# A change to a kernel

A Trainium2 kernel in raw Bass. Each change is traced through the code before it is run; then its result is given, and at the end why.

## The inputs

From the reference program:

~~~python
kernel_name = 'mk_vit_tower_d1_tok_img512_r4_0ab9c4'
~~~

The reference program's inputs, by name, type and shape:

~~~text
x: float32 [128, 3, 224, 224]
L0_tok_W: float32 [128, 2352]
L0_tok_b: float32 [128]
L0_tok_class_token: float32 [1, 128]
L0_tok_pos_embed: float32 [65, 128]
L0_attn_W_c: float32 [256, 128]
L0_ffn_ln_in_g: float32 [128]
L0_ffn_ln_in_b: float32 [128]
L0_ffn_router_w: float32 [128, 16]
L0_ffn_router_b: float32 [16]
L0_ffn_ew1: float32 [16, 128, 512]
L0_ffn_eb1: float32 [16, 512]
L0_ffn_ew2: float32 [16, 512, 128]
L0_ffn_eb2: float32 [16, 128]
L0_ffn_sw1: float32 [128, 256]
L0_ffn_sb1: float32 [256]
L0_ffn_sw2: float32 [256, 128]
L0_ffn_sb2: float32 [128]
L0_ffn_ff_ln_g: float32 [128]
L0_ffn_ff_ln_b: float32 [128]
L0_ffn_ff_w1: float32 [128, 512]
L0_ffn_ff_b1: float32 [512]
L0_ffn_ff_w2: float32 [512, 128]
L0_ffn_ff_b2: float32 [128]
~~~

## The kernel

This version passes the check below. Parts that the changes do not touch are left out, as marked.

~~~python
from contextlib import ExitStack
import numpy as np
import concourse.bass as bass
from concourse import mybir
F32 = mybir.dt.float32
F32R = mybir.dt.float32r
BF16 = mybir.dt.bfloat16
U32 = mybir.dt.uint32
I32 = mybir.dt.int32
ALU = mybir.AluOpType
ACT = mybir.ActivationFunctionType
AX = mybir.AxisListType
P = 128
D = 128
BATCH, CH, IMG, PATCH = 128, 3, 224, 28
NP = IMG // PATCH
SEQ = NP * NP
KROWS = CH * PATCH
PATCH_TILES = BATCH * SEQ // P
TILES = PATCH_TILES + 1
GT = 4
GTOK = GT * P
GIMG = GTOK // SEQ
GROUPS = PATCH_TILES // GT
TOKENS = TILES * P
E, DH, DS = 16, 512, 256
EC, SC = DH // P, DS // P
TOPK = 2
TEMP = 0.7
SHARED = 0.25
EPS = 1e-5
EROWS = 256
EH = EROWS // P
CAP = -(-TOKENS // EROWS) * EROWS + EROWS
UNITS_DYN = (TOKENS * TOPK + E * (P - 1)) // P - E
SINGLES = E - 1
PAIRS = (UNITS_DYN - SINGLES) // EH
assert SINGLES + EH * PAIRS == UNITS_DYN
SLOTS = []
for _i in range(PAIRS):
    SLOTS.append((EH, _i))
    if _i % 4 == 1 and _i < PAIRS - 2 or _i == PAIRS - 2:
        SLOTS.append((1, sum(1 for h, _ in SLOTS if h == 1)))
assert len(SLOTS) == PAIRS + SINGLES
HALF = [1] * E + [h for h, _ in SLOTS]
# ... lines 46 to 52 stand in the diff
BLOCKS = ((0, 32), (32, 64), (64, KROWS))
EXTRA = PATCH - MAIN
W_TILES = -(-MAIN // 4)
FOURTH = 96
DVE_GAPS = [(0, 0), (0, 2), (0, 4), (1, 4), (1, 6), (1, 0), (1, 2)]
POOL_GAPS = [(0, 1), (0, 3), (0, 5), (0, 6), (0, 7), (1, 3), (1, 5), (1, 7), (1, 1)]
assert MAIN == len(BLOCKS) * EXTRA and MAIN % 4 == 1
QUADS = MAIN // 4
UNITS = QUADS + 1
HALVES = 2
HTOK, HIMG = GTOK // HALVES, GIMG // HALVES
N_LOADS = 18
FILL, EARLY = 7, 12
FIRST_HT = 6
SP_TAILS = 12
assert EARLY % 2 == 0 and EARLY + 4 == GROUPS
SH_ORDER = list(range(GROUPS + 1))
C_ID, C_MASK, C_CLS, C_KEEP, C_IOTA, C_PREF, C_BASE, C_TILE = 0, 128, 192, 193, 194, 210, 338, 354
C_TOK, C_NONE = C_TILE + 1, C_TILE + 1 + TILES
C_CAP = C_NONE + 2
C_SLOT = C_CAP + 2 * EH
S_PAIR, S_ODD, S_TIMES, S_LESS, S_ADD = range(C_SLOT, C_SLOT + 5)
C_END = C_SLOT + 5
ZW = D + 2
V_EB1, V_EB2 = 0, E * EC
V_SB1 = V_EB2 + E
V_SB2 = V_SB1 + SC
V_FB1 = V_SB2 + 1
# ... lines 81 to 83 left out
def constants():
    c = np.zeros((P, C_END), np.float32)
    c[:, C_ID:C_ID + P] = np.eye(P)
    row = np.arange(P) % SEQ
    c[:, C_MASK:C_MASK + SEQ] = np.arange(SEQ)[None] < row[:, None]
    c[:, C_MASK + SEQ - 1] = 1
    c[:, C_CLS] = row == SEQ - 1
    c[:, C_KEEP] = row != SEQ - 1
# ... lines 92 to 98 left out
    c[:, C_CAP:C_CAP + 2 * EH] = TOPK * TOKENS + np.arange(P)[:, None] * 2 * EH + np.arange(2 * EH)[None]
    for t, (h, i) in enumerate(SLOTS):
        c[t, C_SLOT:C_END] = (i, SINGLES + i, 1, 0, P) if h == EH else (PAIRS + i // EH, i, EH, EH * PAIRS, P + i % EH * P)
    return c
def build(nc, consts, x, tok_w, tok_b, cls_tok, pos, w_c, ln_g, ln_b, r_w, r_b, ew1, eb1, ew2, eb2,
          sw1, sb1, sw2, sb2, f_g, f_b, fw1, fb1, fw2, fb2, out):
    with ExitStack() as ctx:
        def sb(name, shape, dt=F32):
            return ctx.enter_context(nc.sbuf_tensor(name, shape, dt))
        def sem(name):
            return ctx.enter_context(nc.semaphore(name))
        def dram(name, shape, dt=F32):
            return nc.dram_tensor(name, shape, dt, kind="Internal").ap()
        z_rows = dram("z_rows", [ZROWS, ZW])
# ... lines 113 to 116 left out
        ident = cst[:, C_ID:C_ID + P]
# ... lines 118 to 125 left out
        fbq = sb("fbq", [P, D])
# ... lines 127 to 131 left out
        ejb = sb("ejb", [P, EXPERT_TILES])
        w_all = sb("w_all", [P, TILES * TOPK])
        base = sb("base", [P, E])
        XCOLS = GIMG * NP * IMG
# ... lines 136 to 148 left out
        W = EC * P
        sw1_t = carve(DS)
        sw2_t = carve(SC * D).rearrange("p (c d) -> p c d", c=SC)
        ht3 = [carve(GTOK) for _ in range(2)]
# ... lines 153 to 156 left out
        W1_LOW = (XCOLS - w1_at) // W
        w2b = [carve(W).rearrange("p (c d) -> p c d", c=EC) for _ in range(4)]
        ehT = [carve(EC * EROWS).rearrange("p (c r) -> p c r", c=EC) for _ in range(2)]
        h2T = [carve(EROWS) for _ in range(2)]
# ... lines 161 to 164 left out
        shs = [carve(SC * GTOK).rearrange("p (c r) -> p c r", c=SC) for _ in range(2)]
        zin = [carve(EH * ZW).rearrange("p (h d) -> p h d", h=EH) for _ in range(4)]
        yout = [carve(EH * D).rearrange("p (h d) -> p h d", h=EH) for _ in range(2)]
        fw1_t = sb("fw1_t", [P, DH])[:, :]
        fw2_t = sb("fw2_t", [P, EC * D])[:, :].rearrange("p (c d) -> p c d", c=EC)
        carved[0] = w1_at
        moe = [carve(GT * D).rearrange("p (t d) -> p t d", t=GT) for _ in range(2)]
# ... lines 172 to 174 left out
        gat = [carve(GT * TOPK * D).rearrange("p (t k d) -> p t k d", t=GT, k=TOPK) for _ in range(2)]
# ... lines 176 to 200 left out
        z = [sb(f"z{u}", [P, GT, ZW]) for u in range(2)]
# ... lines 202 to 231 left out
        dsti = [sb(f"dsti{u}", [P, EH], U32) for u in range(2)]
        dstf = sb("dstf", [P, EXPERT_TILES * EH])
# ... lines 234 to 252 left out
        ejc = sb("ejc", [1, EXPERT_TILES], I32)
        rowj = sb("rowj", [1, EXPERT_TILES], I32)
        tail = sb("tail", [1, E], I32)
        zeros = sb("zeros", [P, EH * ZW])
        zsrc = zeros[:, :].rearrange("p (h d) -> p h d", h=EH)
        bank = [ctx.enter_context(nc.psum_tensor(f"bank{i}", [P, 512], F32)) for i in range(8)]
        def tiles_of(b, w=D):
            return bank[b][:, 0:GT * w].rearrange("p (t d) -> p t d", t=GT)
        pa = bank[0]
        t1, t2, s_ps, t3 = tiles_of(2), bank[3], tiles_of(4), bank[4]
        v_ps, w_ps, t5 = bank[5], bank[3], bank[3]
        SHU_BANK, SHD_BANK = (1, 6), (0, 2)
        TIN_BANK, TEJ_BANK = 7, 0
        H2_STEP = 3
        l_ps = bank[7][:, P:P + GT * E].rearrange("p (t e) -> p t e", t=GT)
        p_ps = bank[7][:, 0:(GT + 1) * E].rearrange("p (t e) -> p t e", t=GT + 1)
# ... lines 269 to 271 left out
        cls_var, cls_rstd, xcls_ready = sem("cls_var"), sem("cls_rstd"), sem("xcls_ready")
        setup_t, wp_t = sem("setup_t"), sem("wp_t")
        cols_ready, xclsT_ready = sem("cols_ready"), sem("xclsT_ready")
        xact_ready, block_moved, xunit_used = sem("xact_ready"), sem("block_moved"), sem("xunit_used")
        gap_zeroed_dve, gap_zeroed_pool = sem("gap_zeroed_dve"), sem("gap_zeroed_pool")
        wp_ready = sem("wp_ready")
        x_loaded = [[sem(f"x_loaded{k}{u}") for u in range(HALVES)] for k in range(2)]
        hF_ready, t1_done, h_ready = sem("hF_ready"), sem("t1_done"), sem("h_ready")
        var1_ready, rstd1_ready, xh_ready = sem("var1_ready"), sem("rstd1_ready"), sem("xh_ready")
        t2_done, xT_ready, s_done, smax_ready = sem("t2_done"), sem("xT_ready"), sem("s_done"), sem("smax_ready")
        e_ready, a_ready, t3_done, aT_ready = sem("e_ready"), sem("a_ready"), sem("t3_done"), sem("aT_ready")
        v_done, vw_ready, w_done, th_ready = sem("v_done"), sem("vw_ready"), sem("w_done"), sem("th_ready")
        var2_ready, rstd2_ready, z_ready = sem("var2_ready"), sem("rstd2_ready"), sem("z_ready")
        r_ready, t5_done, hT_ready, l_done = sem("r_ready"), sem("t5_done"), sem("hT_ready"), sem("l_done")
        rs_ready = sem("rs_ready")
        gate_ready, gexp_ready, m2_ready, p_done, pos_ready = (
            sem("gate_ready"), sem("gexp_ready"), sem("m2_ready"), sem("p_done"), sem("pos_ready"))
        dve_step = sem("dve_step")
        r_free, hT_free = sem("r_free"), sem("hT_free")
        z_free = [sem(f"z_free{u}") for u in range(2)]
        tab_step, tab_ready, spare_zeroed = sem("tab_step"), sem("tab_ready"), sem("spare_zeroed")
        tails_first, tails_zeroed = sem("tails_first"), sem("tails_zeroed")
        tail_ready, ejb_done, ejt_ready, tej_done = sem("tail_ready"), sem("ejb_done"), sem("ejt_ready"), sem("tej_done")
        w1_loaded = [sem(f"w1_loaded{u}") for u in range(FIRST)]
        w1_low, w1_high, w1f_ready = sem("w1_low"), sem("w1_high"), sem("w1f_ready")
        w2_loaded = [sem(f"w2_loaded{u}") for u in range(4)]
        zin_loaded = [sem(f"zin_loaded{u}") for u in range(4)]
        tin_done, h2T_ready, up_done, eh_ready = sem("tin_done"), sem("h2T_ready"), sem("up_done"), sem("eh_ready")
# ... lines 300 to 306 stand in the diff
        sh_loaded, sw_high, sw_parts = sem("sh_loaded"), sem("sw_high"), sem("sw_parts")
        shu_done, shu_used, shr_ready = sem("shu_done"), sem("shu_used"), sem("shr_ready")
        gat_loaded = [sem(f"gat_loaded{u}") for u in range(2)]
        fw_parts, h4l_ready, mix0_done = sem("fw_parts"), sem("h4l_ready"), sem("mix0_done")
        hth_ready, htl_ready = sem("hth_ready"), sem("htl_ready")
        u_done, u_used = sem("u_done"), sem("u_used")
        shd_done, mix_done = sem("shd_done"), sem("mix_done")
        var4_ready, rstd4_ready, nmr_ready, z4_ready, tz_done, h4T_ready = (
            sem("var4_ready"), sem("rstd4_ready"), sem("nmr_ready"), sem("z4_ready"), sem("tz_done"), sem("h4T_ready"))
        ffd_done, res_ready, out_ready, out_stored = (
            sem("ffd_done"), sem("res_ready"), sem("out_ready"), sem("out_stored"))
        wait_carried = sem("wait_carried")
        dve_step3 = sem("dve_step3")
        A_STEPS, R_STEPS = 7, 16
        FF_BANK = (0, 1, 2, 3)
        FFD_BANK = (4, 7)
        DVE_STEPS, DVE_STEPS3 = A_STEPS + R_STEPS, 2
        def bc(ap, shape):
            return ap.to_broadcast(shape)
        def groups(eng, first, last, body):
            assert (last - first) % 2 == 0
            with eng.Fori(0, (last - first) // 2) as i:
                for j in range(first, first + 2):
                    body(i * 2 + j, j % 2, i + j // 2)
        def one(body, g):
            body(g, g % 2, g // 2)
        def plain(eng):
            eng.sem_inc(wait_carried, 1)
        def sh_tiles(i):
            return GT if SH_ORDER[i] < GROUPS else 1
        def ht_in(i):
            w = sh_tiles(i) * P
            return r_res[:, i * GTOK:i * GTOK + w] if i < EARLY else ht3[i % 2][:, 0:w]
# ... lines 340 to 346 stand in the diff
            return sum(1 for h in HALF[E:j + 1] if h == 1)
        def col(n):
            return cols[:, n:n + 1]
        def half(k, u):
            return xb[k].rearrange("p (u t x) -> p u t x", u=HALVES, x=PATCH)[:, u]
        def block_parts(k, u, n):
            lo, hi = BLOCKS[n]
            buf = half(k, u)
            hi = lo + P - FOURTH
            return buf[FOURTH:P, :, n * EXTRA:(n + 1) * EXTRA], buf[lo:hi, :, MAIN:PATCH]
        def zero_gap(eng, g, b, done):
            w = XCOLS // GIMG
            eng.memset(xb[g][2 * 32:FOURTH, b * w:(b + 1) * w], 0.0).then_inc(done, 1)
        def units_before(g, u):
            return g * (HALVES * UNITS) + u * UNITS
        def row_numbers(eng, src):
            return nc.values_load_multi_w_load_instructions(src, engines=[eng.engine], min_val=0, max_val=ZROWS - EROWS)[1]
        def zero_tails(eng, lo, hi):
            eng.wait_ge(tail_ready, 1)
            for n in range(lo, hi, 4):
                for row in row_numbers(eng, tail[0:1, n:n + 4]):
                    eng.dma_start(z_rows[bass.ds(row, EROWS)].rearrange("(p h) d -> p h d", p=P), zsrc)\
                       .then_inc(tails_first if n < FIRST else tails_zeroed, 16)
        block = ctx.enter_context(nc.Block())
        @block.sync
        def _(sp):
            def load_x(g, k, u):
                for b in range(u * HIMG, (u + 1) * HIMG):
# ... lines 375 to 378 left out
                    dst = xb[k][0:KROWS].rearrange("p (b n w) -> p b n w", b=GIMG, n=NP)[:, b]
                    for c in range(CH):
                        src = x[bass.ds(g * GIMG + b, 1), c].rearrange("o (n y) w -> y (o n) w", y=PATCH)
                        sp.dma_start(dst[c:KROWS:CH], src).then_inc(x_loaded[k][u], 16)
# ... lines 383 to 385 left out
            def stores(r, k, h, nt=GT):
                tile = r * GT - GT if nt == GT else PATCH_TILES
                sp.wait_ge(hT_ready, r + 1)
                sp.dma_start(ht_dram[:, bass.ds(tile, nt)],
                             hT[:, 0:nt * P].rearrange("p (t c) -> p t c", t=nt)).then_inc(hT_free, 16)
                sp.wait_ge(r_ready, r + 1)
                sp.dma_start(r_dram[:, bass.ds(tile, nt)], rr[:, 0:nt]).then_inc(r_free, 16)
# ... lines 393 to 406 left out
                one(step, g)
            def load_ht(i):
                q, nt = SH_ORDER[i], sh_tiles(i)
                sp.wait_ge(hT_free, 16 * (q + 2) if nt == GT else 16)
                if i >= EARLY + 2:
                    sp.wait_ge(htl_ready, i - 1)
                sp.dma_start(ht_in(i).rearrange("p (t c) -> p t c", t=nt),
                             ht_dram[:, q * GT:q * GT + nt]).then_inc(ht_loaded[i], 16)
            sp.wait_ge(xact_ready, units_before(GROUPS - 1, 0))
            for dst, src in ((sw1_t, sw1), (sw2_t, sw2.rearrange("(c p) d -> p c d", p=P)),
                             (sbq[:, :], sb2.partition_broadcast(P))):
                sp.dma_start(dst, src).then_inc(sh_loaded, 16)
            def load_w1(e, done):
                sp.dma_start(w1all[:, e * W:(e + 1) * W], ew1[e]).then_inc(done, 16)
            for i in range(FIRST_HT):
                load_ht(i)
            for e in range(FIRST):
                load_w1(e, w1_loaded[e])
            one(stores, GROUPS - 3)
            sp.wait_ge(memset_done, 1)
            for i in range(FIRST_HT, EARLY):
                load_ht(i)
            for e in range(FIRST, W1_LOW):
                load_w1(e, w1_low)
            one(stores, GROUPS - 2)
            sp.wait_ge(xact_ready, units_before(GROUPS, 0))
            for j in range(4):
# ... lines 434 to 439 stand in the diff
            def second_weight(j):
                ex = j if j < E else sp.value_load(ejc[0:1, j:j + 1], min_val=0, max_val=E - 1)
                sp.wait_ge(down_done, j - 3)
                sp.dma_start(w2b[j % 4], ew2[bass.ds(ex, 1)].rearrange("o (c p) d -> p (o c) d", p=P))\
# ... lines 444 to 460 stand in the diff
                for dst, src in ((fw1_t, fw1), (fw2_t, fw2.rearrange("(c p) d -> p c d", p=P)),
                                 (fbq[:, :], fb2.partition_broadcast(P))):
                    sp.dma_start(dst, src).then_inc(w3_loaded, 16)
                load_ht(EARLY)
# ... lines 465 to 471 stand in the diff
                g = (j - R_FROM) // 4
                if j % 4 == 0 and 0 <= g < GROUPS:
                    sp.dma_start(r_res[:, g * GTOK:(g + 1) * GTOK].rearrange("p (t d) -> p t d", t=GT),
                                 r_dram[:, g * GT:(g + 1) * GT]).then_inc(r_loaded, 16)
                if j % 4 == 0 and g == GROUPS:
# ... lines 477 to 483 stand in the diff
            res3 = r_res.rearrange("p (t d) -> p t d", d=D)
            def store_out(q):
                sp.wait_ge(out_ready, q + 2)
                for i in range(2):
                    sp.dma_start(images[bass.ds(q, 1), i, 1:SEQ + 1].rearrange("o s t d -> (o s) t d"),
                                 res3[i * SEQ:(i + 1) * SEQ, bass.ds(q * GT, GT)]).then_inc(out_stored, 16)
            def store_cls():
                sp.wait_ge(out_ready, GROUPS + 2)
                sp.dma_start(out[:, 0], res3[:, PATCH_TILES]).then_inc(out_stored, 16)
            def load_gat(q, k, nt=GT):
                if not (isinstance(q, int) and q < 2):
                    sp.wait_ge(mix_done, q - 1)
                src = y_tok[0:TOPK * TOKENS].rearrange("(p t k) d -> p t (k d)", p=P, k=TOPK)
                sp.dma_start(gat[k][:, 0:nt].rearrange("p t k d -> p t (k d)"), src[:, bass.ds(q * GT, nt)])\
                  .then_inc(gat_loaded[k], 16)
            def step3(q, k, h):
                load_gat(q + 5, 1 - k)
                store_out(q)
            for i in range(EARLY + 2, GROUPS + 1):
                load_ht(i)
            for k in range(2):
                sp.wait_ge(y_free[k], stores_to(EXPERT_TILES - 2 + k))
            for q in range(2):
                load_gat(q, q)
            for q in range(2, 5):
                load_gat(q, q % 2)
            step3(0, 0, 0)
# ... lines 511 to 517 left out
        def _(act):
            loads = [(vecs[V_EB1:V_EB2], eb1.rearrange("e (c p) -> (e c) p", p=P)),
                     (vecs[V_EB2:V_SB1], eb2), (vecs[V_SB1:V_SB2], sb1.rearrange("(c p) -> c p", p=P)),
                     (vecs[V_SB2:V_FB1], sb2.unsqueeze(0)), (vecs[V_FB1:V_FB2], fb1.rearrange("(c p) -> c p", p=P)),
                     (vecs[V_FB2:V_LG], fb2.unsqueeze(0)), (vecs[V_LG:V_LB], ln_g.unsqueeze(0)),
                     (vecs[V_LB:V_FG], ln_b.unsqueeze(0)), (vecs[V_FG:V_FB], f_g.unsqueeze(0)),
                     (vecs[V_FB:V_TB], f_b.unsqueeze(0)), (vecs[V_TB:V_END], tok_b.unsqueeze(0)),
                     (pos_t[0:SEQ], pos[1:SEQ + 1]), (pos_t[SEQ:P], pos[1:SEQ + 1]),
                     (hcls[:, :], cls_tok[0].partition_broadcast(P)), (pos0, pos[0].partition_broadcast(P)),
                     (wc[:, :, :], w_c.rearrange("(k f) o -> f k o", k=2)), (rw[:, :], r_w),
                     (rb[:, :], r_b.partition_broadcast(P))]
            assert len(loads) == N_LOADS
            for dst, src in loads:
                act.dma_start(dst, src).then_inc(ld_const, 16)
# ... lines 532 to 535 left out
            for b in range(W_TILES):
                n = min(4, MAIN - 4 * b)
                act.wait_ge(wp_t, b + 1)
                act.activation(wp[:, 4 * b:4 * b + n].rearrange("p x h -> p (x h)"), bank[b][:, 0:n * P], ACT.Copy)\
                   .then_inc(wp_ready, 1)
            def copy_units(g, k, lo, hi):
                for n in range(lo, hi):
# ... lines 543 to 548 left out
                    src = half(k, u)
                    if i < QUADS:
                        ins = act.activation(xquad[i].rearrange("p q t j -> p t q j"),
                                             src[:, :, 4 * i:4 * i + 4].rearrange("p t (q j) -> p t q j", j=2), ACT.Copy)
                    else:
                        ins = act.activation(xlast[:, :], src[:, :, MAIN - 1], ACT.Copy)
# ... lines 555 to 597 left out
            def sh_silu(i):
                w = sh_tiles(i) * P
                for c in range(SC):
# ... lines 601 to 603 left out
                    act.activation(shs[i % 2][:, c, 0:w], bank[SHU_BANK[c]][:, 0:w], ACT.Silu, bias=col(V_SB1 + c))\
# ... lines 605 to 651 left out
            act.activation(cols[:, :], bank[7][:, 0:V_END], ACT.Copy).then_inc(cols_ready, 1)
            act.wait_ge(setup_t, 2)
            act.activation(xclsT, bank[7][:, P:2 * P], ACT.Copy).then_inc(xclsT_ready, 1)
            act.activation(xs[:, :, SEQ - 1], bank[7][:, P:P + GIMG], ACT.Copy)
# ... lines 656 to 682 left out
            def take_in(j):
                if j >= 2 and HALF[j - 2] == EH:
                    act.wait_ge(h2l_ready, pairs_to(j - 2))
                elif j >= 2:
                    act.wait_ge(up_done, (j - 1) * EC)
                act.wait_ge(tin_done, j + 1)
                w = HALF[j] * P
                act.activation(h2T[j % 2][:, 0:w], bank[TIN_BANK][:, 0:w], ACT.Identity, scale=col(V_LG), bias=col(V_LB))\
                   .then_inc(h2T_ready, 1)
            def silus(j):
                if j + 1 < EXPERT_TILES:
                    take_in(j + 1)
                ex = j if j < E else act.value_load(ejc[0:1, j:j + 1], min_val=0, max_val=E - 1)
                w = HALF[j] * P
                for c in range(EC):
# ... lines 698 to 700 left out
                    act.activation(ehT[j % 2][:, c, 0:w], bank[1 + c][:, 0:w], ACT.Silu, bias=cols[:, bass.ds(ex * EC + c, 1)])\
# ... lines 702 to 706 left out
            for j in range(EXPERT_TILES):
# ... lines 708 to 710 left out
            def silu3(n, b, dst, bias, w):
                act.wait_ge(u_done, n + 1)
                act.activation(dst[:, 0:w], bank[b][:, 0:w], ACT.Silu, bias=bias).then_inc(u_used, 1)
            def z_in(q, nt=GT):
                act.wait_ge(tz_done, q + 1)
                act.activation(h4T[:, 0:nt * P], bank[5][:, 0:nt * P], ACT.Identity, scale=col(V_FG), bias=col(V_FB))
                act.activation(h4h[:, 0:nt * P], bank[5][:, 0:nt * P], ACT.Identity, scale=col(V_FG), bias=col(V_FB))\
# ... lines 718 to 747 left out
        def _(pool):
# ... lines 749 to 755 left out
            def rstd(var_ready, n, dst, var, ready):
                pool.wait_ge(var_ready, n)
                pool.tensor_tensor(dst, var, neghalf[:, 0:var.shape[1]], ALU.pow).then_inc(ready, 1)
            pool.wait_ge(memset_done, 1)
            for u in range(2):
                at = SPARE_AT + u * EROWS
                pool.dma_start(z_rows[at:at + EROWS].rearrange("(p h) d -> p h d", p=P), zsrc).then_inc(z_free[u], 16)
            rstd(cls_var, 1, rstd1[:, 0:1], var1[:, 0:1], cls_rstd)
            def scatter(r, k, nt=GT, first=0):
# ... lines 765 to 767 left out
                for t in range(first, nt):
                    for s in range(TOPK):
                        n = t * TOPK + s
                        pool.indirect_dma_start(z_rows, bass.IndirectOffsetOnAxis(posg[k][:, n:n + 1], 0),
# ... lines 772 to 786 left out
            def store_y(j):
                pool.wait_ge(yout_ready, j + 1)
                plain(pool)
                if j < E:
                    u, i = quarter(j)
                    pool.indirect_dma_start(y_tok, bass.IndirectOffsetOnAxis(dsti[u][:, i:i + 1], 0),
                                            yout[u][:, i], None).then_inc(y_quarter[j % 4], 16)
                    return
                for i in range(HALF[j]):
                    pool.indirect_dma_start(y_tok, bass.IndirectOffsetOnAxis(dsti[j % 2][:, i:i + 1], 0),
                                            yout[j % 2][:, i], None).then_inc(y_free[j % 2], 16)
            for j in range(EXPERT_TILES):
                store_y(j)
            def norms3(q, k, h, nt=GT):
# ... lines 801 to 804 left out
                res = r_res[:, bass.ds(q * GTOK, nt * D)].rearrange("p (t d) -> p t d", t=nt)
# ... lines 806 to 811 left out
        def _(dve):
            def move_block(g, k, h, u, n):
                if n == 0:
                    dve.wait_ge(x_loaded[k][u], h * (16 * HIMG * CH) + 16 * HIMG * CH)
                dst, src = block_parts(k, u, n)
                dve.tensor_copy(dst, src).then_inc(block_moved, 1)
# ... lines 818 to 829 left out
            dve.tensor_copy(zsrc[:, :, D:ZW], bc(cst[:, C_NONE:C_NONE + 2].unsqueeze(1), [P, EH, 2])).then_inc(memset_done, 1)
# ... lines 831 to 833 left out
            for j, (lo, hi) in enumerate(BLOCKS):
                for c in range(CH):
                    first = lo + (c - lo) % CH
                    rows = len(range(first, hi, CH))
                    y = (first - c) // CH
                    at = FOURTH + first - lo
                    dve.tensor_copy(wlaid[:, at:at + CH * (rows - 1) + 1:CH, j * EXTRA:(j + 1) * EXTRA],
                                    wnat[:, c, y:y + rows, MAIN:PATCH]).then_inc(w_laid, 1)
# ... lines 842 to 859 left out
            link(dve.tensor_copy(ejb[:, 0:E], iota))
# ... lines 861 to 874 left out
            def stats(src, nt, st, mv, link, settle):
                for t in range(nt):
                    ins = dve.bn_stats(st[:, t], src(t))
# ... lines 878 to 882 left out
            def normalise(dst, src, mv, scale, nt):
                for t in range(nt):
                    ins = dve.tensor_scalar(dst[:, t, 0:D], src[:, t], mv[:, t, 0:1], scale[:, t:t + 1],
                                            ALU.subtract, ALU.mult)
                return ins
            mask3 = bc(mask.unsqueeze(1), [P, GT, SEQ])
# ... lines 889 to 903 left out
            def sh_rows(i):
# ... lines 905 to 908 left out
                dve.tensor_tensor(sh_res[:, q * GTOK:q * GTOK + nt * D].rearrange("p (t d) -> p t d", t=nt),
                                  tiles_of(SHD_BANK[i % 2])[:, 0:nt], bc(sbq[:, :].unsqueeze(1), [P, nt, D]), ALU.add)\
                   .then_inc(shr_ready, 1)
            def body(r, k, h_, nt=GT, attn=True, ahead=2, lead=False, fill=False):
# ... lines 913 to 928 left out
                if attn:
                    dve.wait_ge(t1_done, r + 1)
                    dve.tensor_tensor(h[k][:, :, :], t1, bc(pos_t[:, :].unsqueeze(1), [P, GT, D]), ALU.mult)\
# ... lines 932 to 941 left out
                src = h[1 - k][:, 0:nt] if nt == GT else hcls[:, :].unsqueeze(1)
                settle(link(dve.scalar_tensor_tensor(out=h2[:, 0:nt], in0=th3[:, 0:nt], scalar=0.5, in1=src,
# ... lines 944 to 953 left out
                if attn:
# ... lines 955 to 960 left out
                    dve.tensor_tensor(s_t[:, :, :], s_t[:, :, :], bc(mx[:, :].unsqueeze(2), [P, GT, SEQ]),
                                      ALU.subtract).then_inc(smax_ready, 1)
                move(2)
                if attn:
# ... lines 965 to 970 left out
                    for i in range(2):
                        q = slice(i * SEQ, (i + 1) * SEQ)
                        ins = dve.tensor_tensor(a_bd[q, :, q], s_t[q], bc(rsm[q, :].unsqueeze(2), [SEQ, GT, SEQ]), ALU.mult)
# ... lines 974 to 980 left out
                dve.tensor_copy(z[k][:, 0:nt, D:D + 1], cst[:, bass.ds(tile + C_TOK, nt)].unsqueeze(2))
# ... lines 982 to 1001 left out
                settle(link(dve.tensor_tensor(lg[:, 0:nt], l_ps[:, 0:nt], bc(rb[:, :].unsqueeze(1), [P, nt, E]), ALU.add)))
# ... lines 1003 to 1016 left out
                settle(link(dve.tensor_tensor(oh[:, 0:nk], bc(iota.unsqueeze(1), [P, nk, E]),
                                              bc(i2[:, 0:nk].unsqueeze(2), [P, nk, E]), ALU.is_equal)))
                oh4 = oh[:, 0:nk].rearrange("p (t k) e -> p t k e", k=TOPK)
                dve.tensor_tensor(m2[:, 0:nt], oh4[:, :, 0], oh4[:, :, 1], ALU.add).then_inc(m2_ready, 1)
                dve.tensor_copy(z[k][:, 0:nt, D + 1:ZW], i8[:, 0:nt, 0:1])
# ... lines 1022 to 1025 left out
                base4 = bc(base[:, :].unsqueeze(1), [P, nt, E])
# ... lines 1027 to 1036 left out
                w_out = w_all[:, bass.ds(slot, nk)].rearrange("p (t k) -> p t k", k=TOPK)
                dve.tensor_tensor(w_out, d18[:, 0:nt, E:E + TOPK], bc(rgsm[:, 0:nt].unsqueeze(2), [P, nt, TOPK]), ALU.mult)
# ... lines 1039 to 1061 left out
            def split_w1(j):
                ex = dve.value_load(ejc[0:1, j:j + 1], min_val=0, max_val=E - 1)
                w1 = w1all[:, bass.ds(ex * W, W)]
                if HALF[j] == 1:
# ... lines 1066 to 1086 left out
            def table_sums():
                tlink(dve.scalar_tensor_tensor(out=odd[:, :], in0=p, scalar=float(-EH), in1=nt[:, :], op0=ALU.mult, op1=ALU.add))
# ... lines 1089 to 1104 left out
            def table_rows():
# ... lines 1106 to 1115 left out
                dve.tensor_scalar(ejd[:, :], ident[:, 0:DYN], ejt[:, 0:1], None, ALU.mult).then_inc(ejt_ready, 1)
            def table_out():
                dve.wait_ge(tej_done, 1)
                tlink(dve.tensor_scalar(ejc[:, E:], bank[TEJ_BANK][0:1, 0:DYN], float(E - 1), None, ALU.min))
                tlink(dve.tensor_copy(rowj[:, E:], bank[TEJ_BANK][0:1, P:P + DYN]))
                dve.wait_ge(ejb_done, 1)
                tlink(dve.tensor_copy(ejb[:, E:], bank[TEJ_BANK][:, 2 * P:2 * P + DYN]))
# ... lines 1123 to 1125 left out
            for i in range(FILL + 2, EARLY):
                if i + 2 < EARLY:
                    ht_low(i + 2)
                sh_rows(i - 1)
            def rows_out(j):
                ex = j if j < E else dve.value_load(ejc[0:1, j:j + 1], min_val=0, max_val=E - 1)
                n, nh = j % 2, HALF[j]
                bias = eb2_rows[:, bass.ds(ex * D, D)]
                if j < E:
                    u, i = quarter(j)
                    if j >= 4:
                        dve.wait_ge(y_quarter[j % 4], j // 4 * 16)
                    dve.wait_ge(dstf_ready, j + 1)
                    dve.tensor_tensor(dsti[u][:, i:i + 1], dstf[:, j * EH:j * EH + 1],
                                      cst[:, C_CAP + j % 4:C_CAP + j % 4 + 1], ALU.min)
                    dve.wait_ge(down_done, j + 1)
                    dve.tensor_tensor(yout[u][:, i], bank[5 + n][:, 0:D], bias, ALU.add).then_inc(yout_ready, 1)
                    return
                if j < E + 2:
                    for u in range(2):
                        dve.wait_ge(y_quarter[2 * n + u], E // 4 * 16)
                else:
                    dve.wait_ge(y_free[n], stores_to(j - 2))
                dve.wait_ge(dstf_ready, j + 1)
                dve.tensor_tensor(dsti[n][:, 0:nh], dstf[:, j * EH:j * EH + nh],
                                  cst[:, C_CAP + n * EH:C_CAP + n * EH + nh], ALU.min)
                dve.wait_ge(down_done, j + 1)
                dve.tensor_tensor(yout[n][:, 0:nh], bank[5 + n][:, 0:nh * D].rearrange("p (h d) -> p h d", h=nh),
# ... lines 1154 to 1165 stand in the diff
                    dve.tensor_tensor(h2l[n], h2T[n], h2h[n], ALU.subtract).then_inc(h2l_ready, 1)
            def fb2_rows(g, nt=GT):
                dve.wait_ge(r_loaded, g * 16 + 16)
                res = r_res[:, g * GTOK:g * GTOK + nt * D].rearrange("p (t d) -> p t d", t=nt)
                dve.tensor_tensor(res, res, bc(fbq[:, :].unsqueeze(1), [P, nt, D]), ALU.add)
            def step2(j):
                if j + 1 < EXPERT_TILES:
                    split_rows(j + 1)
                if E + 2 <= j + 2 < EXPERT_TILES:
                    split_w1(j + 2)
                rows_out(j - 1) if j >= 1 else None
                if j == 2:
                    table_counts()
                if j == 3:
                    table_sums()
                if j == 4:
                    table_places()
                if j == 5:
                    table_rows()
                if j == 8:
# ... lines 1186 to 1192 stand in the diff
                g = (j - R_FROM) // 4
                if j % 4 == 0 and 0 <= g <= GROUPS:
                    fb2_rows(g, GT if g < GROUPS else 1)
            sh_rows(EARLY - 1)
            dve.wait_ge(shu_done, SC * EARLY)
            split_rows(0)
            dve.wait_ge(eb2_loaded, 16)
            for j in range(EXPERT_TILES):
                if j == E - 5:
                    dve.wait_ge(w1_low, 16 * (W1_LOW - FIRST))
                    dve.wait_ge(w1_high, 16 * (E - W1_LOW))
                    for e in range(FIRST):
                        dve.wait_ge(w1_loaded[e], 16)
                step2(j)
            dve.wait_ge(up_done, EXPERT_TILES * EC)
            ht_low(EARLY)
            ht_low(EARLY + 1)
            rows_out(EXPERT_TILES - 1)
            def add_rows(q, k, s, nt, done):
                for t in range(nt):
                    sh = sh_res[:, bass.ds(q * GTOK + t * D, D)]
                    w = w_all[:, bass.ds(q * (GT * TOPK) + (t * TOPK + s), 1)]
                    ins = dve.scalar_tensor_tensor(out=moe[k][:, t], in0=gat[k][:, t, TOPK - 1 - s], scalar=w,
                                                   in1=sh if s == 0 else moe[k][:, t], op0=ALU.mult, op1=ALU.add)
                ins.then_inc(done, 1)
            def mix(q, k, h_, nt=GT):
                dve.wait_ge(gat_loaded[k], h_ * 16 + 16)
                if not (isinstance(q, int) and q < 2):
# ... lines 1221 to 1248 left out
            def out3(q, k, nt=GT):
                dve.wait_ge(res_ready, q + 1)
                dve.wait_ge(ffd_done, q + 1)
                res = r_res[:, bass.ds(q * GTOK, nt * D)].rearrange("p (t d) -> p t d", t=nt)
# ... lines 1253 to 1290 left out
        def _(pe):
# ... lines 1292 to 1294 left out
            for s in range(MAIN):
                ins = pe.transpose(bank[s // 4][:, (s % 4) * P:(s % 4 + 1) * P], wlaid[:, :, s], ident)
# ... lines 1297 to 1307 left out
            def transposes(dst, src, nt, done):
                for t in range(nt):
                    ins = pe.transpose(dst(t), src(t), ident)
# ... lines 1311 to 1343 left out
            def sh_up(i):
# ... lines 1345 to 1347 left out
                for c in range(SC):
                    if i > 0:
                        pe.wait_ge(shu_used, SC * (i - 1) + c + 1)
                    for n, (wt, v) in enumerate(terms):
                        ins = pe.matmul(bank[SHU_BANK[c]][:, 0:w], wt[:, c * P:(c + 1) * P], v[i % 2][:, 0:w],
                                        start=n == 0, stop=n == len(terms) - 1)
                    ins.then_inc(shu_done, 1)
            def sh_down(i):
# ... lines 1356 to 1358 left out
                for t in range(sh_tiles(i)):
                    for c in range(SC):
                        ins = pe.matmul(bank[SHD_BANK[i % 2]][:, t * P:(t + 1) * P], shs[i % 2][:, c, t * P:(t + 1) * P],
# ... lines 1362 to 1421 left out
            patch(0, 0, 4)
            pe.wait_ge(ld_const, 16 * N_LOADS)
            pe.transpose(bank[7][:, 0:V_END], vecs, ident[0:V_END, 0:V_END]).then_inc(setup_t, 1)
            patch(0, 4, 5)
            pe.wait_ge(cols_ready, 1)
            pe.wait_ge(xcls_ready, 1)
            pe.transpose(bank[7][:, P:2 * P], xcls, ident).then_inc(setup_t, 1)
            patch(0, 5, 6)
            pe.wait_ge(xclsT_ready, 1)
            pe.matmul(w_ps[:, 0:P], xclsT, wc[:, 1], start=True, stop=True).then_inc(w_done, 1)
            patch(0, UNITS, HALVES * UNITS)
            body(0, 0, 0, nt=1)
            groups(pe, 1, GROUPS - 1, body)
            body(GROUPS - 1, 1, GROUPS // 2 - 1, ahead=False, fill=True)
            sh_down(4)
            sh_up(6)
            sh_down(5)
            sh_up(FILL)
            t_zz(GROUPS, 0)
            gates(GROUPS, 0)
            sh_down(FILL - 1)
            ranks(GROUPS)
            sh_up(FILL + 1)
            sh_down(FILL)
            sh_up(FILL + 2)
            sh_down(FILL + 1)
            for i in range(FILL + 3, EARLY):
# ... lines 1449 to 1460 stand in the diff
                if HALF[j] == EH:
                    pe.wait_ge(h2l_ready, pairs_to(j))
                    pe.wait_ge(w1l_ready, pairs_to(j))
                    terms = ((w1h[n], h2h[n]), (w1h[n], h2l[n]), (w1l[n], h2h[n]))
                else:
                    pe.wait_ge(h2T_ready, j + 1)
                    if j < FIRST:
                        pe.wait_ge(w1_loaded[j], 16)
                    elif j < W1_LOW:
                        pe.wait_ge(w1_low, 16 * (W1_LOW - FIRST))
                    elif j < E:
                        pe.wait_ge(w1_high, 16 * (E - W1_LOW))
                    else:
                        pe.wait_ge(w1f_ready, singles_to(j))
                    terms = ((w1all[:, j * W:(j + 1) * W] if j < E else w1f, h2T[n][:, 0:P]),)
                for c in range(EC):
                    if j > 0:
                        pe.wait_ge(eh_ready, j * EC + (c + 1 - EC))
                    for i, (wt, v) in enumerate(terms):
                        ins = pe.matmul(bank[1 + c][:, 0:w], wt[:, c * P:(c + 1) * P], v,
                                        start=i == 0, stop=i == len(terms) - 1)
                    ins.then_inc(up_done, 1)
            def down(j):
                n = j % 2
                pe.wait_ge(w2_loaded[j % 4], j // 4 * 16 + 16)
                if j > 1:
                    pe.wait_ge(yout_ready, j - 1)
                pe.wait_ge(eh_ready, j * EC + EC)
                for i in range(HALF[j]):
                    for c in range(EC):
                        ins = pe.matmul(bank[5 + n][:, i * P:(i + 1) * P], ehT[n][:, c, i * P:(i + 1) * P],
                                        w2b[j % 4][:, c], start=c == 0, stop=c == EC - 1)
                ins.then_inc(down_done, 1)
            def table():
                pe.wait_ge(ejt_ready, 1)
                for c in range(2):
                    ins = pe.transpose(bank[TEJ_BANK][0:1, c * P:(c + 1) * P], ejt[:, c:c + 1], ident)
# ... lines 1498 to 1503 stand in the diff
                if j + 1 < EXPERT_TILES:
                    t_in(j + 1)
                up(j)
                if j >= 1:
                    down(j - 1)
                if j == 7:
                    table()
            down(EXPERT_TILES - 1)
            def in_parts(dst, c, terms, nt):
                for i, (w, v) in enumerate(terms):
                    ins = pe.matmul(dst, w[:, c * P:(c + 1) * P], v[:, 0:nt * P], start=i == 0, stop=i == len(terms) - 1)
                ins.then_inc(u_done, 1)
            def t_z(q, nt=GT):
                pe.wait_ge(z4_ready, q + 1)
                transposes(lambda t: bank[5][:, t * P:(t + 1) * P], lambda t: z4[:, t], nt, tz_done)
            def ff_up(q, nt=GT):
                pe.wait_ge(h4l_ready, q + 1)
                for c in range(EC):
                    in_parts(bank[FF_BANK[c]][:, 0:nt * P], c, ((fw1h, h4h), (fw1h, h4l), (fw1l, h4h)), nt)
            def ff_down(q, k, nt=GT):
                if not (isinstance(q, int) and q == 0):
                    pe.wait_ge(out_ready, q)
                for c in range(EC):
                    pe.wait_ge(u_used, q * EC + c + 1)
                    for t in range(nt):
                        ins = pe.matmul(bank[FFD_BANK[k]][:, t * P:(t + 1) * P], ffs[:, c, t * P:(t + 1) * P], fw2_t[:, c],
                                        start=c == 0 and t == 0, stop=c == EC - 1 and t == nt - 1)
                ins.then_inc(ffd_done, 1)
            pe.wait_ge(w3_loaded, 48)
            pe.wait_ge(fw_parts, 1)
            pe.wait_ge(yout_ready, EXPERT_TILES)
            sh_up(EARLY)
            for i in range(EARLY + 1, GROUPS + 1):
                sh_up(i)
                sh_down(i - 1)
            sh_down(GROUPS)
            t_z(0)
            pe.wait_ge(shr_ready, GROUPS + 1)
            def step3(q, k, h, z1=GT, now=GT):
                ff_up(q, now)
# ... lines 1544 to 1549 stand in the diff
            step3(GROUPS, 0, GROUPS // 2, z1=0, now=1)
_INS = ["x", "L0_tok_W", "L0_tok_b", "L0_tok_class_token", "L0_tok_pos_embed", "L0_attn_W_c", "L0_ffn_ln_in_g",
        "L0_ffn_ln_in_b", "L0_ffn_router_w", "L0_ffn_router_b", "L0_ffn_ew1", "L0_ffn_eb1", "L0_ffn_ew2", "L0_ffn_eb2",
        "L0_ffn_sw1", "L0_ffn_sb1", "L0_ffn_sw2", "L0_ffn_sb2", "L0_ffn_ff_ln_g", "L0_ffn_ff_ln_b", "L0_ffn_ff_w1",
        "L0_ffn_ff_b1", "L0_ffn_ff_w2", "L0_ffn_ff_b2"]
def kernel(**inputs):
    import numpy as _np
    import concourse.bacc as _bacc
    from concourse import mybir as _mybir
    from concourse.bass_utils import run_bass_kernel_spmd as _run
    nc = _bacc.Bacc("TRN2", target_bir_lowering=False, num_devices=1)
    arrays, args = {"consts": constants()}, []
    for name in _INS:
        arrays[f"in_{name}"] = _np.ascontiguousarray(inputs[name])
    for name, a in arrays.items():
        args.append(nc.dram_tensor(name, a.shape, _mybir.dt.from_np(a.dtype), kind="ExternalInput").ap())
    out = nc.dram_tensor("out_0", (BATCH, SEQ + 1, D), _mybir.dt.float32, kind="ExternalOutput").ap()
    build(nc, *args, out)
    r = _run(nc, [arrays], core_ids=[0])
    return r.results[0]["out_0"]
~~~

## The check

Each version is built for the chip and then run in the instruction-level simulator with its race detector on. The run must end, and the outputs must be finite and agree with the reference within bounds. A version can fail by a data race, a semaphore race, a deadlock, NaN or inf, wrong values, a read of memory that it has not written, or a refusal by the build. The simulator fills memory that was never written with NaN and refuses most reads of bytes that still belong to an earlier tile. The race detector takes semaphore waits and drains, with what follows from them, as order. Queue order serves between TensorE's matmuls and transposes, except in the row-tile case below; on another engine it does not order a compute instruction's write after an earlier compute instruction's read, whatever the distance. It also counts as data races, when nothing orders them, two engines on one PSUM bank and 32-partition quadrant, reads included; two matmuls from different row tiles of one tiling mode into one bank and quadrant; and two Pool instructions in which different Q7 cores both read or both write the same 16 partitions, the cores being counted from each operand's start partition. A wait on an engine's compute instruction covers its earlier compute instructions. Most reads of SBUF or PSUM bytes last written under another tensor's name are refused, padding included.

## Change 1, to the kernel above

~~~diff
--- before.py
+++ after.py
@@ -46,7 +46,7 @@
 EXPERT_TILES = len(HALF)
 SPARE_TILES = 2
 FIRST, DYN = 4, EXPERT_TILES - E
-R_FROM, W3_AT = 20, 10
+R_FROM, W3_AT, W3_SPLIT = 20, 26, 46
 SPARE_AT = E * CAP + EROWS
 ZROWS = SPARE_AT + SPARE_TILES * EROWS
 MAIN = 21
@@ -300,7 +300,8 @@
         w1h_ready, w1l_ready, h2h_ready, h2l_ready = sem("w1h_ready"), sem("w1l_ready"), sem("h2h_ready"), sem("h2l_ready")
         down_done, eb2_loaded, yout_ready = sem("down_done"), sem("eb2_loaded"), sem("yout_ready")
         y_free = [sem(f"y_free{u}") for u in range(2)]
-        y_quarter = [sem(f"y_quarter{u}") for u in range(4)]
+        zin_more = [sem(f"zin_more{u}") for u in range(4)]
+        y_quarter = y_free + [sem(f"y_more{u}") for u in range(2)]
         w3_loaded, r_loaded = sem("w3_loaded"), sem("r_loaded")
         ht_loaded = [sem(f"ht_loaded{i}") for i in range(GROUPS + 1)]
         dstf_ready = sem("dstf_ready")
@@ -340,7 +341,12 @@
         def pairs_to(j):
             return sum(1 for h in HALF[:j + 1] if h == EH)
         def stores_to(j):
-            return 16 * sum(HALF[E + j % 2:j + 1:2])
+            return E // 4 * 16 + 16 * sum(HALF[E + j % 2:j + 1:2])
+        def rows_in(j):
+            if j < E:
+                m = j % 8
+                return zin[m // 2][:, j % 2:j % 2 + 1], zin_loaded[m] if m < 4 else zin_more[m - 4], j // 8 * 16 + 16
+            return zin[j % 4][:, 0:HALF[j]], zin_loaded[j % 4], E // 8 * 16 + (j - E) // 4 * 16 + 16
         def quarter(j):
             return j % 4 // 2, j % 2
         def singles_to(j):
@@ -434,6 +440,8 @@
                 sp.dma_start(w2b[j], ew2[j].rearrange("(c p) d -> p c d", p=P)).then_inc(w2_loaded[j], 16)
             sp.wait_ge(xunit_used, units_before(GROUPS, 0))
             sp.dma_start(eb2_rows, eb2.rearrange("e d -> (e d)").partition_broadcast(P)).then_inc(eb2_loaded, 16)
+            for e in range(W1_LOW, E):
+                load_w1(e, w1_high)
             one(stores, GROUPS - 1)
             one(stores, GROUPS)
             zero_tails(sp, 0, FIRST)
@@ -444,17 +452,18 @@
                   .then_inc(w2_loaded[j % 4], 16)
             def expert_rows(j):
                 row = j * CAP if j < E else sp.value_load(rowj[0:1, j:j + 1], min_val=0, max_val=ZROWS - EROWS)
-                sp.wait_ge(dstf_ready, j - 3) if j >= 4 else None
-                sp.dma_start(zin[j % 4][:, 0:HALF[j]], z_rows[bass.ds(row, HALF[j] * P)].rearrange("(p h) d -> p h d", p=P))\
-                  .then_inc(zin_loaded[j % 4], 16)
+                if 8 <= j < E:
+                    sp.wait_ge(dstf_ready, j - 7)
+                elif j >= E:
+                    sp.wait_ge(dstf_ready, j - 3)
+                dst, loaded, _ = rows_in(j)
+                sp.dma_start(dst, z_rows[bass.ds(row, HALF[j] * P)].rearrange("(p h) d -> p h d", p=P)).then_inc(loaded, 16)
             zero_tails(sp, FIRST, SP_TAILS)
             sp.wait_ge(tails_first, 16 * FIRST)
             sp.wait_ge(z_free[0], 16 + 16 * TOPK + 16 * TOPK * GT * GROUPS // 2)
             sp.wait_ge(z_free[1], 16 + 16 * TOPK * GT * GROUPS // 2)
             for j in range(FIRST):
                 expert_rows(j)
-            for e in range(W1_LOW, E):
-                load_w1(e, w1_high)
             def last_stage_loads():
                 sp.wait_ge(r_free, 16 * (GROUPS + 1))
                 sp.wait_ge(hT_free, 16 * (GROUPS + 1))
@@ -465,7 +474,8 @@
                 load_ht(EARLY + 1)
                 sp.wait_ge(htl_ready, EARLY)
             sp.wait_ge(tails_zeroed, 16 * (E - FIRST))
-            expert_rows(FIRST)
+            for j in range(FIRST, 8):
+                expert_rows(j)
             for j in range(FIRST, EXPERT_TILES):
                 if j == W3_AT:
                     last_stage_loads()
@@ -477,7 +487,9 @@
                     sp.dma_start(r_res[:, PATCH_TILES * D:], r_dram[:, PATCH_TILES]).then_inc(r_loaded, 16)
                 if j + 1 == E:
                     sp.wait_ge(tab_ready, 1)
-                if j + 1 < EXPERT_TILES:
+                if j + 4 < E:
+                    expert_rows(j + 4)
+                if E <= j + 1 < EXPERT_TILES:
                     expert_rows(j + 1)
                 second_weight(j)
             images = out.rearrange("(g t i) s d -> g i s t d", t=GT, i=2)
@@ -1154,12 +1166,13 @@
                                   bc(bias.unsqueeze(1), [P, nh, D]), ALU.add).then_inc(yout_ready, 1)
             def split_rows(j):
                 n, nh = j % 2, HALF[j]
+                rows, _, _ = rows_in(j)
                 dve.wait_ge(h2T_ready, j + 1)
                 if nh == EH:
                     dve.wait_ge(up_done, j * EC - EC)
                     dve.tensor_copy(h2h[n], h2T[n]).then_inc(h2h_ready, 1)
-                dve.scalar_tensor_tensor(out=dstf[:, j * EH:j * EH + nh].unsqueeze(2), in0=zin[j % 4][:, 0:nh, D + 1:ZW],
-                                         scalar=ejb[:, j:j + 1], in1=zin[j % 4][:, 0:nh, D:D + 1],
+                dve.scalar_tensor_tensor(out=dstf[:, j * EH:j * EH + nh].unsqueeze(2), in0=rows[:, :, D + 1:ZW],
+                                         scalar=ejb[:, j:j + 1], in1=rows[:, :, D:D + 1],
                                          op0=ALU.is_equal, op1=ALU.add).then_inc(dstf_ready, 1)
                 if nh == EH:
                     dve.wait_ge(h2h_ready, pairs_to(j))
@@ -1186,7 +1199,7 @@
                     table_out()
                 if j == E - 5 or j == E - 3:
                     split_w1(E + (j - E + 5) // 2)
-                if j == R_FROM - 2:
+                if j == W3_SPLIT:
                     dve.wait_ge(w3_loaded, 48)
                     tlink(dve.tensor_copy(fw1h, fw1_t))
                     dve.tensor_tensor(fw1l, fw1_t, fw1h, ALU.subtract).then_inc(fw_parts, 1)
@@ -1449,12 +1462,16 @@
                 sh_up(i)
                 sh_down(i - 1)
             sh_down(EARLY - 1)
+            def keep_busy(b, n):
+                for _ in range(n):
+                    pe.transpose(bank[b][:, 3 * P:4 * P], ident, ident)
             def t_in(j):
-                pe.wait_ge(zin_loaded[j % 4], j // 4 * 16 + 16)
+                rows, loaded, n = rows_in(j)
+                pe.wait_ge(loaded, n)
                 if j > 0:
                     pe.wait_ge(h2T_ready, j)
                 for i in range(HALF[j]):
-                    ins = pe.transpose(bank[TIN_BANK][:, i * P:(i + 1) * P], zin[j % 4][:, i, 0:D], ident)
+                    ins = pe.transpose(bank[TIN_BANK][:, i * P:(i + 1) * P], rows[:, i, 0:D], ident)
                 ins.then_inc(tin_done, 1)
             def up(j):
                 n, w = j % 2, HALF[j] * P
@@ -1498,6 +1515,7 @@
                 ins.then_inc(tej_done, 1)
                 pe.matmul(bank[TEJ_BANK][:, 2 * P:2 * P + DYN], ones[:, :], ejd[:, :], start=True, stop=True)\
                   .then_inc(ejb_done, 1)
+            keep_busy(3, 10)
             t_in(0)
             pe.wait_ge(shr_ready, EARLY)
             for j in range(EXPERT_TILES):
@@ -1544,6 +1562,7 @@
                 if z1:
                     t_z(q + 1, z1)
                 ff_down(q, k, now)
+            keep_busy(6, 20)
             step3(0, 0, 0)
             groups(pe, 1, GROUPS - 1, step3)
             step3(GROUPS - 1, 1, GROUPS // 2 - 1, z1=1)
~~~

### Trace

1. The hunks in diff order.
   - Constants: `W3_AT` goes 10→26, `W3_SPLIT = 46` is new, `R_FROM` stays 20.
   - Semaphores: `zin_more[0..3]` is new; `y_quarter` becomes `y_free + y_more`.
   - Helpers: `stores_to` gains `E // 4 * 16`; `rows_in(j)` maps experts onto eight half slots of `zin`.
   - SP: the `w1_high` loads move ahead of `stores(GROUPS-1)`. `expert_rows` gets new waits, experts 4..7 load before the loop, and the lookahead becomes j+4 below E.
   - DVE: `split_rows` reads `rows`; the fw1 split with its `w3_loaded` wait moves from j = 18 to j = 46.
   - PE: `keep_busy` transposes go into bank 3 before `t_in(0)` and into bank 6 before `step3(0,0,0)`; `t_in` uses `rows_in`.

2. `y_quarter` sharing. Is 64 on `y_free[0]` or `y_free[1]` ambiguous?
   - Stores 0,4,8,12 raise `y_free[0]` to 64, and 1,5,9,13 raise `y_free[1]` to 64. Stores 2,6,.. and 3,7,.. raise the `y_more` pair.
   - `rows_out(16)` has n = 0 and waits for `y_quarter[0]` and `[1]` at 64, which are the users of `yout[0]`. `rows_out(17)` waits for the `y_more` pair, the users of `yout[1]`.
   - `store_y(17)` raises `y_free[1]` again, but it needs `yout_ready` 18, which DVE gives after the wait in `rows_out(16)`.
   - `rows_out(18)` waits for 64 + 16·HALF[16], the exact total issued by then. The final SP waits use the same sum. This is consistent.

3. `rows_in` slots and reuse.
   - First trips: j = 0,1 use the `zin[0]` halves with `zin_loaded[0]`, `[1]`; j = 2,3 use `zin[1]`; j = 4..7 use `zin[2]`, `zin[3]` with `zin_more[0..3]`, each waiting for 16.
   - Middle: `expert_rows(8)` rewrites slot 0 after `dstf_ready` ≥ 1. `split_rows(0)` gives that after `h2T_ready` ≥ 1, and ACT waits for `tin_done` 1, so the PE and DVE reads are both over. Its count is 32.
   - Change of regime: j = 16 takes all of `zin[0]`, last used by 8 and 9, with `dstf_ready` ≥ 13. j = 17 takes `zin[1]` (10, 11) at ≥ 14; j = 18 takes `zin[2]` (12, 13) at ≥ 15; j = 19 takes `zin[3]` (14, 15) at ≥ 16. Each bound covers its users.
   - Counts: `zin_loaded[0]` receives load 0, load 8, then load 16, and `rows_in(16)` asks for 32+16 = 48. `zin_loaded[1..3]` go the same way with 17, 18, 19. No wait can be filled by a later load, since each load follows the previous `t_in` wait through `dstf_ready`.

4. `w1_high` moved earlier. Are the bytes free?
   - `W1_LOW = (XCOLS - w1_at) // W` puts these weights from the end of the first x buffer into the second, just below `w2b`.
   - The moved loads stand after `sp.wait_ge(xact_ready, units_before(GROUPS, 0))` and after the `xunit_used` wait, so all ACT copies out of x and the PE unit reads are over. Part of the carving is left out, so the exact extent is not printed. Consumers wait for the full `16 * (E - W1_LOW)`.

5. `keep_busy(3, 10)`.
   - It writes columns 384:512 of bank 3 from `ident`, an F32 square, which is legal for PE.
   - The last other user of bank 3 is t5 of `t_zz(GROUPS, 0)`, whose evacuation gives `hT_ready`. `gates(GROUPS, 0)` comes earlier on PE and consumes hT; its wait line is left out.
   - The Trainium skill says a `first_mm` write clears the bits of the whole bank. `up(0)` opens its own group in bank 3 with start set, so nothing is lost.

6. `keep_busy(6, 20)`.
   - Bank 6 was read by ACT in `sh_silu` and by DVE in `rows_out`. `pe.wait_ge(shr_ready, GROUPS + 1)` stands just before; it follows the last shared down product, which needs both silus. `pe.wait_ge(yout_ready, EXPERT_TILES)` covers DVE. Stage three uses banks 0..5 and 7. No conflict appears.

7. The late `last_stage_loads`, the SP side. It held the waits for `r_free`, `hT_free` and `htl_ready`. Which accesses now run ahead of them?
   - At SP j = 20 and 24, g = 0 and 1: `r_dram` groups 0 and 1 are loaded into `r_res` columns 0:1024.
   - Those two `r_dram` groups were stored long before, and reuse of `rr` needs their `r_free`; that ACT wait is in left-out lines.
   - The overwritten bytes are `ht_in(0)` and `ht_in(1)`. DVE executes `dve.wait_ge(shu_done, SC * EARLY)` before `split_rows(0)`, and SP has waited for `dstf_ready` 17 by then, so those reads are over.

8. The late `last_stage_loads`, the DVE side. It also loads `fbq`: `(fbq[:, :], fb2.partition_broadcast(P))` with `.then_inc(w3_loaded, 16)`. Who reads `fbq`, and after which wait?
   - `fb2_rows(g)` waits only for `r_loaded` at 16g+16, then executes `dve.tensor_tensor(res, res, bc(fbq[:, :]...), ALU.add)`.
   - `step2` calls it when `j % 4 == 0 and 0 <= g <= GROUPS` with `g = (j - R_FROM) // 4`, so first at j = 20.
   - Before the change, DVE waited for `w3_loaded` 48 at j = 18, and SP issued the load at j = 10. Now that wait is at j = 46 and SP issues the load at j = 26.

9. Can SP still get to j = 26 before DVE's read at j = 20?
   - To reach it, SP passes `expert_rows(26)` at its j = 25, which waits for `dstf_ready` ≥ 23, i.e. `split_rows(22)`.
   - DVE runs `split_rows(22)` in `step2(21)`, after `step2(20)` and its `fb2_rows(0)`.
   - The `r_loaded` wait is met by SP at j = 20, so DVE does not stall there.
   - On every schedule, therefore, `fb2_rows(0)` reads `fbq` before the DMA that writes it is issued. `fbq` is its own `sb` tensor, and ACT's eighteen printed loads do not include it.

10. Later calls.
   - `fb2_rows(1)` in `step2(24)` has no order against the SP load at j = 26, because `dstf_ready` 23 covers only up to `step2(21)`. `fb2_rows(2)` at j = 28 waits for `r_loaded` 48, whose last load SP issues after the `fbq` load on the same queue. The first is a possible data race, later than step 9.
   - `fw1_t` and `fw2_t` are read after the j = 46 wait or after PE's own `w3_loaded` wait.

11. Ranking. The certain and earliest fault is the DVE read of never-written `fbq` at j = 20. The `fbq` race comes after it. The forecast is a read of unwritten memory; the same fault could be reported as NaN or as a race.

Verdict before the run: it reads memory that it has not written, or goes out of bounds (chance of passing: 3 in 100).

### Result

The version read memory that it had not written, or went out of bounds.

~~~text
RuntimeError: Attempt to read data for sbuf tensor fbq (id: 13) accessed memory that's uninitialized
~~~

## Trying a fix

Step 8 found it: `fbq` in the message is read by `fb2_rows(0)` at j = 20, while `W3_AT` = 26 delays its load. An early load and a wait before j = 20 also cure step 10's race; `R_FROM` = 24 would drop group 16, at j = 88 of 88 tiles.

~~~diff
--- before.py
+++ after.py
@@ -468,6 +468,5 @@
                 sp.wait_ge(r_free, 16 * (GROUPS + 1))
                 sp.wait_ge(hT_free, 16 * (GROUPS + 1))
-                for dst, src in ((fw1_t, fw1), (fw2_t, fw2.rearrange("(c p) d -> p c d", p=P)),
-                                 (fbq[:, :], fb2.partition_broadcast(P))):
+                for dst, src in ((fw1_t, fw1), (fw2_t, fw2.rearrange("(c p) d -> p c d", p=P))):
                     sp.dma_start(dst, src).then_inc(w3_loaded, 16)
                 load_ht(EARLY)
@@ -477,4 +476,5 @@
             for j in range(FIRST, 8):
                 expert_rows(j)
+            sp.dma_start(fbq[:, :], fb2.partition_broadcast(P)).then_inc(w3_loaded, 16)
             for j in range(FIRST, EXPERT_TILES):
                 if j == W3_AT:
@@ -1200,4 +1200,6 @@
                 if j == E - 5 or j == E - 3:
                     split_w1(E + (j - E + 5) // 2)
+                if j == R_FROM - 2:
+                    dve.wait_ge(w3_loaded, 16)
                 if j == W3_SPLIT:
                     dve.wait_ge(w3_loaded, 48)
~~~

DVE waits for the `fbq` load at j = 18, before every `fb2_rows`. The two weight loads follow `dstf_ready` 23, which DVE gives after that wait, so they cannot fill its 16; the total stays 48 for the later waits. SP issues the new load before its loop, so no cycle arises. The remaining risk is a hidden race in the early `r_dram` loads, the moved `w1_high` loads or bank 3, whose guards are partly left out. Chance of passing: 82 in 100.

The patched version passed the check.

The pass confirms that an early `fbq` load and a wait at j = 18 cure the fault; a chip has not run the patched version. It adds little order: one wait on a load issued before SP's loop. It gives up postponing `fbq`, while the `fw1` and `fw2` loads and the fw1 split stay late. No run tested the moved `w1_high` loads, `keep_busy` or the `zin` halves alone.

## Why change 1 failed

The deciding rule is the check's ban on reading memory that was never written. Before the change, one wait for the full `w3_loaded` count at `R_FROM - 2` stood in front of all calls of `fb2_rows`, and so covered a reader that waits only for `r_loaded`. A chip would be harmed too (not run): group 0 at least would add whatever SBUF held.

The trace in hindsight. The forecast was right, and steps 8 and 9 decided it. Recounted, 26 - 3 = 23, and `split_rows(22)` falls in `step2(21)`, so both steps hold. The race of step 10, `fb2_rows(1)` against the load, was never reached in the first run; the patched version lacks it, since its wait at j = 18 precedes that read. Its pass also supports steps 2 to 6, whose hunks it keeps. Step 4 rested on partly omitted carving, step 5 on an unseen wait inside `gates`, and step 7 on unseen ACT waits for `r_free`.

To carry over. When a group of loads sharing one semaphore is postponed together with its consumer's wait, list every tensor in the group and every reader of each. A reader placed after the old wait but before the new one loses the protection that the old wait gave it.
